# A change to a kernel

A Trainium2 kernel in raw Bass. Each change is traced through the code before it is run; then its result is given, and at the end why.

## The inputs

From the reference program:

~~~python
kernel_name = 'mk_conv_preact_d1_conv_nchw64_r2_b7154a'
_drawn_inputs = setup_inputs
def setup_inputs(seed: int=0):
    np.random.seed(seed)
    _w = jnp.asarray
    def _rec_inputs():
        import jax
        import jax.numpy as jnp
        _gk = jax.random.key(seed)
        x = -7.109e-05 + 0.9999 * jax.random.normal(jax.random.fold_in(_gk, 1), (16, 32, 128, 128), jnp.float32)
        return x
    x = _rec_inputs()
    def _L0_conv_setup():
        import jax, jax.numpy as jnp
        from jax import lax
        import numpy as np
        B, C, H, W = (16, 32, 128, 128)
        K = 3
        PAD = (K - 1) // 2
        key = jax.random.key(seed)
        ks = jax.random.split(key, 5)
        x = jax.random.normal(ks[0], (B, C, H, W), dtype=jnp.float32)
        w1 = jax.random.normal(ks[1], (C * K * K, C), dtype=jnp.float32) * 0.1
        b1 = jax.random.normal(ks[2], (C * K * K,), dtype=jnp.float32) * 0.1
        fscale = jax.random.normal(ks[3], (C,), dtype=jnp.float32) * 0.1
        conv_bias = jax.random.normal(ks[4], (C,), dtype=jnp.float32) * 0.1
        return {'x': x, 'w1': w1, 'b1': b1, 'fscale': fscale, 'conv_bias': conv_bias}
    _L0_conv_all = _L0_conv_setup()
    _L0_conv_in = {k: v for k, v in _L0_conv_all.items() if k in ('w1', 'b1', 'fscale', 'conv_bias')}
    del _L0_conv_all
    return {'x': x, 'L0_conv_w1': _L0_conv_in['w1'], 'L0_conv_b1': _L0_conv_in['b1'], 'L0_conv_fscale': _L0_conv_in['fscale'], 'L0_conv_conv_bias': _L0_conv_in['conv_bias']}
def setup_inputs(seed=0):
    import zlib
    import numpy as np
    out = dict(_drawn_inputs(seed))
    spreads = {}
    factors = {}
    for name, (base, spread) in spreads.items():
        noise = np.random.default_rng([zlib.crc32(name.encode()), seed]).standard_normal(out[name].shape)
        drawn = base * np.exp(spread * noise) if base else spread * noise
        out[name] = jnp.asarray(drawn.astype(out[name].dtype))
    for name, factor in factors.items():
        out[name] = (out[name] * factor).astype(out[name].dtype)
    return out
~~~

## The kernel

This version passes the check below. Parts that the changes do not touch are left out, as marked.

~~~python
from contextlib import ExitStack
import numpy as np
import concourse.bass as bass
from concourse import mybir
F32 = mybir.dt.float32
ALU = mybir.AluOpType
ACT = mybir.ActivationFunctionType
AX_X = mybir.AxisListType.X
B, C, H, W = 16, 32, 128, 128
TAPS = 3
PARITIES, ROWS, SLOTS = 2, 16, 4
HALF = ROWS * SLOTS
PARTS = PARITIES * HALF
GROUPS = C // SLOTS
STEP = ROWS - 2
BLOCKS = (H - 2) // STEP
COLS = W // PARITIES
STRIDE = COLS + 2
SPAN = BLOCKS * COLS
PAIRED = 7
HALVED = BLOCKS - PAIRED
BANK = 512
BANKS = 2
START = BANK - PAIRED * COLS
END = BANK + HALVED * COLS
LAID = BLOCKS * STRIDE
CONV_TILES = 3
WARM = 240
START_AHEAD = 3
PIECES = ((0, 1), (1, BLOCKS))
IMAGE = H * W
EPS = 1e-5
TINY = 1e-18
SETS = TAPS * TAPS
MATRICES = GROUPS * TAPS
TRIPLES = HALF // TAPS
XBUFS, OBUFS = 5, 2
LOADS = 2
STORES = 2
FIRST_LOADS = 8
PAIR = 2
PAIRS = GROUPS // PAIR
BIASES = TAPS * C + TAPS
INPUTS = BIASES + SLOTS
NEVER = -1e30
_AT = {}
_N = 0
# ... lines 48 to 51 left out
CONST_COLS = _N
def place():
    p = np.arange(PARTS)
    return p // HALF, p % HALF // SLOTS, p % SLOTS
def phases():
    _, row, slot = place()
    return (row + slot) % TAPS
# ... lines 59 to 64 left out
    def put(name, value):
        a, b = _AT[name]
        c[:value.shape[0], a:b] = value.reshape(value.shape[0], -1)
# ... lines 68 to 73 left out
    centre = np.zeros((PARTS, GROUPS, TAPS, TAPS), np.float32)
# ... lines 75 to 77 left out
    spread = np.zeros((PARTS, INPUTS), np.float32)
# ... lines 79 to 101 left out
    gate = np.stack([fscale.reshape(SLOTS, GROUPS)[slot], conv_bias.reshape(SLOTS, GROUPS)[slot]], axis=1)
# ... lines 103 to 108 left out
        rows = v[:, :, :, STEP * k:STEP * k + ROWS]
        laid[:, :, :, :, :, k, 1:1 + COLS] = rows.transpose(0, 5, 3, 1, 2, 4)
    for k in range(PAIRED, BLOCKS):
        rows = w[:, :, :, STEP * k:STEP * k + ROWS].transpose(0, 3, 1, 2, 4)
# ... lines 113 to 120 left out
        first = 0 if k == 0 else 1
        last = ROWS if k == BLOCKS - 1 else ROWS - 1
        rows = slice(STEP * k + first, STEP * k + last)
# ... lines 124 to 129 left out
def build(nc, x, w1r, gate, const, out):
    with ExitStack() as ctx:
        def sb(name, shape, dt=F32):
            return ctx.enter_context(nc.sbuf_tensor(name, shape, dt))
        def ps(name, shape):
            return ctx.enter_context(nc.psum_tensor(name, shape, F32))
        def sem(name):
            return ctx.enter_context(nc.semaphore(name))
        cst = sb("cst", [PARTS, CONST_COLS])
        w1s = sb("w1s", [PARTS, GROUPS * SETS * SLOTS])
        gates = sb("gates", [PARTS, 2, GROUPS])
        ones = sb("ones", [PARTS, GROUPS * 2])
        minus_half = sb("minus_half", [PARTS, GROUPS])
        eps = sb("eps", [PARTS, GROUPS])
# ... lines 144 to 151 left out
        def const_of(name):
            a, b = _AT[name]
            return cst[:, a:b]
# ... lines 155 to 158 left out
        pieces = sb("pieces", [PARTS, 2, GROUPS, len(PIECES), 6])
        row_stats = sb("row_stats", [PARTS, 2, GROUPS, 2])
        shift = sb("shift", [PARTS, 2, 2, GROUPS])
        moments = sb("moments", [PARTS, 2, GROUPS])
        square = sb("square", [PARTS, GROUPS])
        dev_mean = sb("dev_mean", [PARTS, GROUPS])
# ... lines 165 to 167 left out
        inv_std = sb("inv_std", [PARTS, 2, GROUPS])
# ... lines 169 to 171 left out
        neg_f = factors[:, 0]
        def neg_mean_of(j):
            return shift[:, j % 2, 1]
        avg = sb("avg", [PARTS, GROUPS])
        avg_cols = sb("avg_cols", [PARTS, INPUTS])
        avg_rows = sb("avg_rows", [INPUTS, PARTS])
        sig = sb("sig", [PARTS, GROUPS * SETS, SLOTS + 1])
        less_one = sb("less_one", [PARTS, GROUPS * SETS])
        tap = sb("tap", [PARTS, GROUPS, SETS])
        conv_ps = ps("conv_ps", [128, CONV_TILES, BANKS * BANK])
        stat_ps = ps("stat_ps", [128, 512])
        dyn_ps = ps("dyn_ps", [128, 512])
        band_ps = dyn_ps[:, 320:320 + HALF]
        mean_ps = stat_ps[:, 0:GROUPS]
        zstats_ps = stat_ps[:, GROUPS:3 * GROUPS]
        avg_ps = stat_ps[0:INPUTS, 128:128 + PARTS]
        first_loaded = [sem(f"first_loaded{k}") for k in range(FIRST_LOADS)]
        x_loaded = [[sem(f"x_loaded{b}_{h}") for h in range(LOADS)] for b in range(XBUFS)]
        outs_free = [sem(f"outs_free{b}") for b in range(OBUFS)]
        gates_loaded = sem("gates_loaded")
        weights_loaded = sem("weights_loaded")
        consts_loaded = sem("consts_loaded")
        ones_set = sem("ones_set")
# ... lines 195 to 199 left out
        inv_ready = sem("inv_ready")
        last_columns_set = sem("last_columns_set")
        pieces_done = sem("pieces_done")
        counted_ready = sem("counted_ready")
        rows_done = sem("rows_done")
        mean_half = sem("mean_half")
        mean_done = sem("mean_done")
        neg_mean_ready = sem("neg_mean_ready")
        dev_ready = sem("dev_ready")
        square_ready = sem("square_ready")
        moments_ready = sem("moments_ready")
        zstats_half = sem("zstats_half")
        zstats_done = sem("zstats_done")
        zstats_copied = sem("zstats_copied")
        r_ready = sem("r_ready")
# ... lines 215 to 219 left out
        centres_filled = sem("centres_filled")
# ... lines 221 to 223 left out
        avg_ready = sem("avg_ready")
        avg_cols_ready = sem("avg_cols_ready")
# ... lines 226 to 230 left out
        less_one_ready = sem("less_one_ready")
        tap_ready = sem("tap_ready")
# ... lines 233 to 243 left out
        def at_least(eng, s, value):
            if value > 0:
                eng.wait_ge(s, value)
        def matrix_steps(images):
            return 0 if images == 0 else 1 + PAIRS + 2 * (images - 1)
        def wait_for_x(eng, i, g):
            if i == 0:
                per = GROUPS // FIRST_LOADS
                eng.wait_ge(first_loaded[g // per], 16)
            else:
                eng.wait_ge(x_loaded[i % XBUFS][g // (GROUPS // LOADS)], 16 * (i // XBUFS + (i % XBUFS > 0)))
        @block.sync
        def _(sp):
            def load(i):
                per = GROUPS // LOADS
                for h in range(LOADS):
                    if i >= XBUFS:
                        sp.wait_ge(product_ready, GROUPS * (i - XBUFS) + per * (h + 1))
                        sp.wait_ge(linear_ready, GROUPS * (i - XBUFS) + per * (h + 1))
                    sp.dma_start(xs[:, i % XBUFS, per * h:per * (h + 1)].rearrange("p g k w -> p (g k w)"),
                                 x[i][:, per * h * LAID:per * (h + 1) * LAID]).then_inc(x_loaded[i % XBUFS][h], 16)
            def load_first():
                per = GROUPS // FIRST_LOADS
                for k in range(FIRST_LOADS):
                    sp.dma_start(xs[:, 0, per * k:per * (k + 1)].rearrange("p g k w -> p (g k w)"),
                                 x[0][:, per * k * LAID:per * (k + 1) * LAID]).then_inc(first_loaded[k], 16)
            def store(i, first, count):
                sp.dma_start(out[i][:, first * SPAN:(first + count) * SPAN],
                             outs[:, i % OBUFS, first:first + count].rearrange("p g n -> p (g n)")
                             ).then_inc(outs_free[i % OBUFS], 16)
            load_first()
            sp.dma_start(cst[:], const).then_inc(consts_loaded, 16)
            sp.dma_start(gates[:].rearrange("p a g -> p (a g)"), gate).then_inc(gates_loaded, 16)
            sp.dma_start(w1s[:], w1r).then_inc(weights_loaded, 16)
            for i in range(1, XBUFS):
                load(i)
            for i in range(B - 1):
                per = PAIRS // STORES
                for h in range(STORES):
                    sp.wait_ge(out_ready, PAIRS * i + per * (h + 1))
                    store(i, h * per * PAIR, per * PAIR)
                if i + XBUFS < B:
                    load(i + XBUFS)
            for k in range(PAIRS - 1):
                sp.wait_ge(out_ready, PAIRS * (B - 1) + k + 1)
                store(B - 1, k * PAIR, PAIR)
            for k in range(PAIR):
                sp.wait_ge(last_ready, k + 1)
                store(B - 1, (PAIRS - 1) * PAIR + k, 1)
            sp.wait_ge(outs_free[0], 16 * STORES * (B // 2))
            sp.wait_ge(outs_free[1], 16 * STORES * (B // 2 - 1) + 16 * (PAIRS - 1 + PAIR))
        @block.tensor
        def _(pe):
            TOP, BOTTOM = slice(0, HALF), slice(HALF, PARTS)
            def average(rows, cols):
                return const_of("average")[rows, cols]
            def mean_even(j):
                pe.wait_ge(rows_done, j + 1)
                for cols in (TOP, BOTTOM):
                    nc.tensor.matmul(stat_ps[cols, 0:GROUPS], average(TOP, cols), row_stats[TOP, j % 2, :, 0],
                                     start=True, stop=False).then_inc(mean_half, 1)
            def mean_odd(j):
                pe.wait_ge(mean_half, 2 * (j - 1))
                for cols in (TOP, BOTTOM):
                    nc.tensor.matmul(stat_ps[cols, 0:GROUPS], average(BOTTOM, cols), row_stats[BOTTOM, j % 2, :, 0],
                                     start=False, stop=True).then_inc(mean_done, 1)
            def spread_even(j):
                pe.wait_ge(moments_ready, j + 1)
                for cols in (TOP, BOTTOM):
                    nc.tensor.matmul(stat_ps[cols, GROUPS:3 * GROUPS], average(TOP, cols),
                                     moments[TOP].rearrange("p a g -> p (a g)"),
                                     start=True, stop=False).then_inc(zstats_half, 1)
            def spread_odd(j):
                pe.wait_ge(zstats_half, 2 * (j - 1))
                for cols in (TOP, BOTTOM):
                    nc.tensor.matmul(stat_ps[cols, GROUPS:3 * GROUPS], average(BOTTOM, cols),
                                     moments[BOTTOM].rearrange("p a g -> p (a g)"),
                                     start=False, stop=True).then_inc(zstats_done, 1)
            def mean_whole(j):
                pe.wait_ge(rows_done, j + 1)
                nc.tensor.matmul(mean_ps, const_of("average"), row_stats[:, j % 2, :, 0],
                                 start=True, stop=True).then_inc(mean_done, 1)
            def spread_whole(j):
                pe.wait_ge(moments_ready, j + 1)
                nc.tensor.matmul(zstats_ps, const_of("average"), moments[:].rearrange("p a g -> p (a g)"),
                                 start=True, stop=True).then_inc(zstats_done, 1)
            def averages_whole(j):
                pe.wait_ge(avg_cols_ready, j + 1)
                nc.tensor.matmul(avg_ps, avg_cols[TOP], const_of("phase")[TOP],
                                 start=True, stop=True).then_inc(avg_rows_done, 1)
            def dynamics_whole(j):
                pe.wait_ge(constants_set, 1)
                pe.wait_ge(avg_rows_ready, j + 1)
                nc.tensor.matmul(dyn_ps[:, 0:GROUPS * SETS * SLOTS], avg_rows[:], w1s[0:INPUTS],
                                 start=True, stop=True).then_inc(dyn_done, 1)
            def averages(j):
                pe.wait_ge(avg_cols_ready, j + 1)
                for outs_of in (slice(0, HALF), slice(HALF, INPUTS)):
                    nc.tensor.matmul(stat_ps[outs_of, 128:128 + PARTS], avg_cols[TOP, outs_of], const_of("phase")[TOP],
                                     start=True, stop=True).then_inc(avg_rows_done, 1)
            def dynamics_first(j):
                at_least(pe, matrices_ready, matrix_steps(j))
                pe.wait_ge(avg_rows_ready, j + 1)
                for cols in (TOP, BOTTOM):
                    nc.tensor.matmul(dyn_ps[cols, 0:GROUPS * SETS * SLOTS], avg_rows[TOP, cols], w1s[TOP],
                                     start=True, stop=False).then_inc(dyn_half, 1)
            def dynamics_second(j):
                pe.wait_ge(dyn_half, 2 * j)
                for cols in (TOP, BOTTOM):
                    nc.tensor.matmul(dyn_ps[cols, 0:GROUPS * SETS * SLOTS], avg_rows[HALF:INPUTS, cols], w1s[HALF:INPUTS],
                                     start=False, stop=True).then_inc(dyn_done, 1)
            def tile(i, g, half):
                return conv_ps[half, (GROUPS * i + g) % CONV_TILES]
            def paired(i, g, given, taken, k, shift, start, stop):
                at = (TAPS * g + k) * HALF
                return nc.tensor.matmul(tile(i, g, taken)[:, START:BANK], taps[given, i % 2, at:at + HALF],
                                        xs[given, i % XBUFS, g, 0:PAIRED, 1 + shift:1 + shift + COLS],
                                        start=start, stop=stop)
            def halved(i, g, half, k, shift, start, stop):
                at = (TAPS * g + k) * HALF
                return nc.tensor.matmul(tile(i, g, half)[:, BANK:END], taps[half, i % 2, at:at + HALF],
                                        xs[half, i % XBUFS, g, PAIRED:BLOCKS, 1 + shift:1 + shift + COLS],
                                        start=start, stop=stop)
            def across_first(i, g):
                paired(i, g, TOP, BOTTOM, 2, 0, True, False)
                paired(i, g, BOTTOM, TOP, 0, 0, True, False)
            def across_second(i, g):
                paired(i, g, TOP, BOTTOM, 0, 1, False, False).then_inc(to_odd_done, 1)
                paired(i, g, BOTTOM, TOP, 2, -1, False, False).then_inc(to_even_done, 1)
            def own_halves(i, g):
                halved(i, g, TOP, 1, 0, True, False)
                halved(i, g, BOTTOM, 1, 0, True, False)
                halved(i, g, TOP, 2, -1, False, False)
                halved(i, g, BOTTOM, 0, -1, False, False)
                halved(i, g, TOP, 0, 1, False, True)
                halved(i, g, BOTTOM, 2, 1, False, True)
            def own_parity(i, g):
                n = GROUPS * i + g
                pe.wait_ge(to_even_done, n + 1)
                paired(i, g, TOP, TOP, 1, 0, False, True).then_inc(even_done, 1)
                pe.wait_ge(to_odd_done, n + 1)
                paired(i, g, BOTTOM, BOTTOM, 1, 0, False, True).then_inc(odd_done, 1)
            def chain(i, at):
                j = i + 1
                if j < B:
                    if at == 5:
                        averages(j)
                    if at == 7:
                        dynamics_first(j)
                    if at == 8:
                        dynamics_second(j)
                    if at == 0 and j > 1:
                        spread_odd(j)
                j = i + 2
                if j < B:
                    if at == 11:
                        mean_even(j)
                    if at == 12:
                        mean_odd(j)
                    if at == 15:
                        spread_even(j)
            def keep_warm(weights, moving, count):
                for _ in range(count):
                    nc.tensor.matmul(conv_ps[:, CONV_TILES - 1, BANK:BANK + WARM], weights, moving, start=True, stop=True)
            first = xs[:, 0, 0].rearrange("p k w -> p (k w)")
            pe.wait_ge(first_loaded[0], 16)
            for g in range(GROUPS - 1):
                at_least(pe, pieces_done, g)
                keep_warm(first[:, 0:PARTS], first[:, 0:WARM], 1)
            pe.wait_ge(consts_loaded, 16)
            still = (const_of("average"), cst[:, 0:WARM])
            mean_whole(0)
            keep_warm(*still, 1)
            spread_whole(0)
            keep_warm(*still, 4)
            pe.wait_ge(last_columns_set, 1)
            averages_whole(0)
            pe.wait_ge(weights_loaded, 16)
            dynamics_whole(0)
            mean_whole(1)
            keep_warm(*still, 3)
            spread_whole(1)
            tiles = [(i, g) for i in range(B) for g in range(GROUPS)]
            for n, (i, g) in enumerate(tiles):
                chain(i, 2 * g)
                if i == 0 and g % PAIR == 0:
                    pe.wait_ge(matrices_ready, 1 + g // PAIR + 1)
                if i > 0 and g == 0:
                    pe.wait_ge(matrices_ready, matrix_steps(i + 1))
                pe.wait_ge(centred_ready, n + 1)
                at_least(pe, product_ready, n - CONV_TILES + 1)
                across_first(i, g)
# ... lines 436 to 442 left out
        def _(dve):
            def bn(j, g):
                wait_for_x(dve, j, g)
                for k, (a, b) in enumerate(PIECES):
                    ins = nc.vector.bn_stats(pieces[:, j % 2, g, k, :], xs[:, j % XBUFS, g, a:b, 1:1 + COLS])
                ins.then_inc(pieces_done, 1)
            def rows(j):
                dve.wait_ge(pieces_done, GROUPS * (j + 1))
                dve.wait_ge(counted_ready, j + 1)
                for g in range(GROUPS):
                    ins = nc.vector.bn_aggr(row_stats[:, j % 2, g, :], pieces[:, j % 2, g].rearrange("p h s -> p (h s)"))
                ins.then_inc(rows_done, 1)
            def own_taps(j):
                dve.wait_ge(sig_ready, j + 1)
                nc.vector.tensor_reduce(less_one[:], sig[:], AX_X, ALU.add).then_inc(less_one_ready, 1)
                dve.wait_ge(roots_ready, j + 1)
                dve.wait_ge(less_one_ready, j + 1)
                nc.vector.tensor_tensor(tap[:], less_one[:].rearrange("p (g t) -> p g t", g=GROUPS),
                                        roots[:, 1].unsqueeze(2).to_broadcast([PARTS, GROUPS, SETS]),
                                        ALU.mult).then_inc(tap_ready, 1)
            def kept_of(j):
                return taps[:, j % 2].rearrange("p (g k m) -> p g k m", k=TAPS, m=HALF)
            def whole_triples(j, first, last):
                shape = [PARTS, last - first, TAPS, TRIPLES, TAPS]
                values = tap[:, first:last].rearrange("p g (k q) -> p g k q", q=TAPS)
                nc.vector.tensor_tensor(
                    kept_of(j)[:, first:last, :, 0:TRIPLES * TAPS].rearrange("p g k (a q) -> p g k a q", q=TAPS),
                    band_ps[:, 0:TRIPLES * TAPS].rearrange("p (a q) -> p a q", q=TAPS).unsqueeze(1).unsqueeze(1).to_broadcast(shape),
                    values.unsqueeze(3).to_broadcast(shape), ALU.mult).then_inc(matrices_ready, 1)
            def last_column(j):
                values = tap[:].rearrange("p g (k q) -> p g k q", q=TAPS)
                nc.vector.tensor_tensor(
                    kept_of(j)[:, :, :, HALF - 1],
                    band_ps[:, HALF - 1:HALF].unsqueeze(1).to_broadcast([PARTS, GROUPS, TAPS]),
                    values[:, :, :, (HALF - 1) % TAPS], ALU.mult).then_inc(matrices_ready, 1)
            def matrices(j):
                dve.wait_ge(tap_ready, j + 1)
                at_least(dve, even_done, GROUPS * (j - 1))
                at_least(dve, odd_done, GROUPS * (j - 1))
                whole_triples(j, 0, GROUPS)
                last_column(j)
            def first_matrices():
                dve.wait_ge(tap_ready, 1)
                last_column(0)
                for k in range(PAIRS):
                    whole_triples(0, PAIR * k, PAIR * (k + 1))
            def product(i, g):
                n = GROUPS * i + g
                if g == 0:
                    dve.wait_ge(beta_ready, i + 1)
                    at_least(dve, outs_free[i % OBUFS], 16 * STORES * (i // OBUFS))
                dve.wait_ge(even_done, n + 1)
                dve.wait_ge(odd_done, n + 1)
                nc.vector.scalar_tensor_tensor(
                    out=outs[:, i % OBUFS, g].rearrange("p (k w) -> p k w", w=COLS),
                    in0=xs[:, i % XBUFS, g, :, 1:1 + COLS], scalar=beta[:, i % 2, g:g + 1],
                    in1=conv_ps[:, n % CONV_TILES, START:END].rearrange("p (k w) -> p k w", w=COLS),
                    op0=ALU.add, op1=ALU.mult).then_inc(product_ready, 1)
            def add_last(g):
                dve.wait_ge(product_ready, GROUPS * (B - 1) + g + 1)
                dve.wait_ge(linear_ready, GROUPS * (B - 1) + g + 1)
                tile = outs[:, (B - 1) % OBUFS, g]
                nc.vector.tensor_tensor(tile, tile, linear[:, g], ALU.add).then_inc(last_ready, 1)
            for g in range(GROUPS):
                bn(0, g)
            dve.wait_ge(consts_loaded, 16)
            nc.vector.tensor_copy(band_ps, const_of("band")).then_inc(constants_set, 1)
            rows(0)
            nc.vector.tensor_copy(avg_cols[:, TAPS * C:], const_of("spread")[:, TAPS * C:]).then_inc(last_columns_set, 1)
            bn(1, 0)
            bn(1, 1)
            dve.wait_ge(neg_f_ready, 1)
            nc.vector.reciprocal(inv_neg_f[:], neg_f).then_inc(inv_ready, 1)
            nc.vector.tensor_copy(sig[:, :, SLOTS], const_of("centre")).then_inc(centres_filled, 1)
            for g in range(2, GROUPS):
                bn(1, g)
            rows(1)
            bn(2, 0)
            dve.wait_ge(centres_filled, 1)
            own_taps(0)
            first_matrices()
            for g in range(1, START_AHEAD):
                bn(2, g)
            ahead = [(j, g) for j in range(2, B) for g in range(GROUPS)][START_AHEAD:]
            def bn_next(count=1):
                for j, g in ahead[:count]:
                    bn(j, g)
                del ahead[:count]
            for i in range(B):
                nxt, stats = i + 1 < B, i + 2 < B
                product(i, 0)
                bn_next(2 if i == 0 else 1)
                product(i, 1)
                bn_next(3 if i == 0 else 1)
                product(i, 2)
                bn_next()
                if stats:
                    rows(i + 2)
                product(i, 3)
                if nxt:
                    own_taps(i + 1)
                bn_next()
                product(i, 4)
                if nxt:
                    matrices(i + 1)
                bn_next()
                product(i, 5)
                bn_next()
                product(i, 6)
                bn_next()
                if i == B - 1:
                    add_last(GROUPS - 2)
                product(i, 7)
                bn_next()
            add_last(GROUPS - 1)
        @block.scalar
        def _(act):
            act.wait_ge(ones_set, 1)
            nc.scalar.activation(warm[:], ones[:, 0:1], ACT.Sigmoid).then_inc(table_loaded, 1)
            act.wait_ge(table_loaded, 1)
            def negative_mean(j):
                act.wait_ge(mean_done, j + 1 if j < 2 else 2 * j)
                nc.scalar.activation(neg_mean_of(j), mean_ps, ACT.Identity, scale=-1.0).then_inc(neg_mean_ready, 1)
            def fill_margins(j):
                act.wait_ge(neg_mean_ready, j + 1)
                for g in range(0, GROUPS, GROUPS // (FIRST_LOADS if j == 0 else LOADS)):
                    wait_for_x(act, j, g)
                between = xs[:, j % XBUFS].rearrange("p g k w -> p g (k w)")[:, :, STRIDE - 1:STRIDE * PAIRED + STRIDE - 1]
                between = between.rearrange("p g (k w) -> p g k w", w=STRIDE)[:, :, :, 0:2]
                nc.scalar.activation(between, neg_mean_of(j).unsqueeze(2).unsqueeze(3).to_broadcast(
                    [PARTS, GROUPS, PAIRED, 2]), ACT.Identity, scale=-1.0).then_inc(margins_ready, 1)
                nc.scalar.activation(xs[:, j % XBUFS, :, 0:BLOCKS:BLOCKS - 1, 0], neg_mean_of(j).unsqueeze(2).to_broadcast(
                    [PARTS, GROUPS, 2]), ACT.Identity, scale=-1.0).then_inc(margins_ready, 1)
            def centre(j, g):
                act.wait_ge(margins_ready, 2 * (j + 1))
                wait_for_x(act, j, g)
                whole = xs[:, j % XBUFS, g].rearrange("p k w -> p (k w)")
                nc.scalar.activation(whole, whole, ACT.Identity, bias=shift[:, j % 2, 1, g:g + 1]).then_inc(centred_ready, 1)
            def copy_stats(j):
                act.wait_ge(zstats_done, j + 1 if j < 2 else 2 * j)
                nc.scalar.activation(numbers[:, j % 2, VAR], zstats_ps[:, GROUPS:], ACT.Identity,
                                     bias=eps[:, 0:1]).then_inc(zstats_copied, 1)
                nc.scalar.activation(dev_mean[:], zstats_ps[:, 0:GROUPS], ACT.Identity).then_inc(zstats_copied, 1)
            def copy_averages(j):
                act.wait_ge(avg_rows_done, 2 * j + 1)
                nc.scalar.activation(avg_rows[:], avg_ps, ACT.Identity).then_inc(avg_rows_ready, 1)
            def sigmoid(j):
                act.wait_ge(dyn_done, 2 * j + 1)
                at_least(act, less_one_ready, j)
                nc.scalar.activation(sig[:, :, 0:SLOTS], dyn_ps[:, 0:GROUPS * SETS * SLOTS].rearrange("p (a c) -> p a c", c=SLOTS),
                                     ACT.Sigmoid).then_inc(sig_ready, 1)
            def linear_part(i, g):
                n = GROUPS * i + g
                if g == 0:
                    act.wait_ge(gain_ready, i + 1)
                if g % PAIR == 0:
                    at_least(act, out_ready, PAIRS * (i - 1) + g // PAIR + 1)
                act.wait_ge(centred_ready, n + 1)
                nc.scalar.activation(linear[:, g], xs[:, i % XBUFS, g, :, 1:1 + COLS], ACT.Identity,
                                     bias=slope[:, i % 2, 1, g:g + 1], scale=slope[:, i % 2, 0, g:g + 1]).then_inc(linear_ready, 1)
            def count(j):
                act.wait_ge(consts_loaded, 16)
                act.wait_ge(pieces_done, GROUPS * (j + 1))
                nc.scalar.activation(pieces[:, j % 2, :, 1], pieces[:, j % 2, :, 1], ACT.Identity,
                                     scale=const_of("counts")).then_inc(counted_ready, 1)
            count(0)
            negative_mean(0)
            fill_margins(0)
            centre(0, 0)
            copy_stats(0)
            for g in range(1, 5):
                centre(0, g)
            copy_averages(0)
            count(1)
            centre(0, 5)
            sigmoid(0)
            negative_mean(1)
            fill_margins(1)
            centre(0, 6)
            copy_stats(1)
            centre(0, 7)
            for i in range(B):
                nxt, stats = i + 1 < B, i + 2 < B
                for g in range(GROUPS):
                    if nxt and g == 1 and i > 0:
                        copy_stats(i + 1)
                    if nxt and g == 4:
                        copy_averages(i + 1)
                    if nxt and g == 6:
                        sigmoid(i + 1)
                    if stats and g == 6:
                        count(i + 2)
                    linear_part(i, g)
                    if nxt:
                        centre(i + 1, g)
                if stats:
                    negative_mean(i + 2)
                    fill_margins(i + 2)
        @block.gpsimd
        def _(pool):
            nc.gpsimd.memset(ones[:], 1.0).then_inc(ones_set, 1)
            nc.gpsimd.memset(minus_half[:], -0.5).then_inc(ones_set, 1)
            nc.gpsimd.memset(eps[:], EPS).then_inc(ones_set, 1)
            nc.gpsimd.memset(shift[:, :, 0], -1.0).then_inc(ones_set, 1)
            pool.wait_ge(gates_loaded, 16)
            nc.gpsimd.tensor_scalar(neg_fs[:], gates[:, 0], -1.0, None, ALU.mult).then_inc(sides_ready, 1)
            nc.gpsimd.tensor_scalar(above[:], gates[:, 0], TINY, None, ALU.is_ge).then_inc(sides_ready, 1)
            nc.gpsimd.tensor_scalar(below[:], gates[:, 0], -TINY, None, ALU.is_le).then_inc(sides_ready, 1)
            pool.wait_ge(sides_ready, 3)
            nc.gpsimd.tensor_tensor(usable[:], above[:], below[:], ALU.add).then_inc(usable_ready, 1)
            pool.wait_ge(usable_ready, 1)
            nc.gpsimd.tensor_tensor(neg_fs[:], neg_fs[:], usable[:], ALU.mult).then_inc(parts_ready, 1)
            nc.gpsimd.tensor_scalar(stand_in[:], usable[:], TINY, -TINY, ALU.mult, ALU.add).then_inc(parts_ready, 1)
            pool.wait_ge(parts_ready, 2)
            nc.gpsimd.tensor_tensor(neg_f, neg_fs[:], stand_in[:], ALU.add).then_inc(neg_f_ready, 1)
            pool.wait_ge(ones_set, 4)
            pool.wait_ge(consts_loaded, 16)
            pool.wait_ge(neg_f_ready, 1)
            pool.wait_ge(inv_ready, 1)
            def fill_sides():
                nc.gpsimd.tensor_tensor(neg_fcb[:], neg_f, gates[:, 1], ALU.mult).then_inc(factors_ready, 1)
                for k in range(2):
                    nc.gpsimd.tensor_copy(numbers[:, k, CB], gates[:, 1]).then_inc(sides_filled, 1)
                pool.wait_ge(factors_ready, 1)
                nc.gpsimd.tensor_tensor(factors[:, 1], neg_fcb[:], ones[:, 0:GROUPS], ALU.add).then_inc(sides_filled, 1)
                pool.wait_ge(sides_filled, 3)
            def deviation(j):
                pool.wait_ge(zstats_copied, 2 * (j + 1))
                nc.gpsimd.tensor_tensor(inv_std[:, j % 2], numbers[:, j % 2, VAR], minus_half[:], ALU.pow).then_inc(r_ready, 1)
            def second_moments(j):
                pool.wait_ge(rows_done, j + 1)
                pool.wait_ge(neg_mean_ready, j + 1)
                nc.gpsimd.tensor_tensor(moments[:, 0], row_stats[:, j % 2, :, 0], neg_mean_of(j),
                                        ALU.add).then_inc(dev_ready, 1)
                pool.wait_ge(dev_ready, j + 1)
                nc.gpsimd.tensor_tensor(square[:], moments[:, 0], moments[:, 0], ALU.mult).then_inc(square_ready, 1)
                pool.wait_ge(square_ready, j + 1)
                nc.gpsimd.tensor_tensor(moments[:, 1], row_stats[:, j % 2, :, 1], square[:], ALU.add).then_inc(moments_ready, 1)
            def average_columns(j):
                pool.wait_ge(r_ready, j + 1)
                nc.gpsimd.tensor_tensor(avg[:], dev_mean[:], inv_std[:, j % 2], ALU.mult).then_inc(avg_ready, 1)
                pool.wait_ge(avg_ready, j + 1)
                nc.gpsimd.tensor_tensor(avg_cols[:, 0:TAPS * C].rearrange("p (a g) -> p a g", g=GROUPS),
                                        const_of("spread")[:, 0:TAPS * C].rearrange("p (a g) -> p a g", g=GROUPS),
                                        avg[:].unsqueeze(1).to_broadcast([PARTS, TAPS * SLOTS, GROUPS]),
                                        ALU.mult).then_inc(avg_cols_ready, 1)
            def scales(j):
                n = numbers[:, j % 2]
                r = inv_std[:, j % 2].unsqueeze(1).to_broadcast([PARTS, 2, GROUPS])
                nc.gpsimd.tensor_tensor(n[:, G1:GP + 1], factors[:], r, ALU.mult).then_inc(g1_ready, 1)
                pool.wait_ge(g1_ready, j + 1)
                at_least(pool, tap_ready, j)
                nc.gpsimd.tensor_tensor(roots[:], n[:, VAR:G1 + 1], r, ALU.mult).then_inc(roots_ready, 1)
                nc.gpsimd.tensor_tensor(slope[:, j % 2], n[:, GP:CB + 1], shift[:, j % 2], ALU.subtract).then_inc(gain_ready, 1)
                pool.wait_ge(roots_ready, j + 1)
                nc.gpsimd.tensor_tensor(beta[:, j % 2], roots[:, 0], inv_neg_f[:], ALU.mult).then_inc(beta_ready, 1)
            def add_pair(i, k):
                n = GROUPS * i + PAIR * (k + 1)
                pool.wait_ge(product_ready, n)
                pool.wait_ge(linear_ready, n)
                tile = outs[:, i % OBUFS, PAIR * k:PAIR * (k + 1)].rearrange("p g n -> p (g n)")
                nc.gpsimd.tensor_tensor(tile, tile, linear[:, PAIR * k:PAIR * (k + 1)].rearrange("p g n -> p (g n)"),
                                        ALU.add).then_inc(out_ready, 1)
            fill_sides()
            second_moments(0)
            deviation(0)
            average_columns(0)
            scales(0)
            second_moments(1)
            deviation(1)
            average_columns(1)
            for i in range(B):
                nxt, stats = i + 1 < B, i + 2 < B
                if nxt:
                    scales(i + 1)
                add_pair(i, 0)
                add_pair(i, 1)
                if stats:
                    second_moments(i + 2)
                add_pair(i, 2)
                if stats:
                    deviation(i + 2)
                    average_columns(i + 2)
                if i < B - 1:
                    add_pair(i, 3)
def kernel(x, L0_conv_w1, L0_conv_b1, L0_conv_fscale, L0_conv_conv_bias):
    from concourse import bacc
    from concourse.bass_utils import run_bass_kernel_spmd
    w1r, gate = lay_out_weights(np.asarray(L0_conv_w1), np.asarray(L0_conv_b1), np.asarray(L0_conv_fscale),
                                np.asarray(L0_conv_conv_bias))
    arrays = {"x": lay_out_image(np.asarray(x)), "w1r": w1r, "gate": gate, "const": constants()}
    nc = bacc.Bacc("TRN2", target_bir_lowering=False, num_devices=1)
    ins = [nc.dram_tensor(n, a.shape, mybir.dt.from_np(a.dtype), kind="ExternalInput").ap() for n, a in arrays.items()]
    out = nc.dram_tensor("out", (B, PARTS, GROUPS * SPAN), F32, kind="ExternalOutput").ap()
    build(nc, *ins, out)
    return gather_image(run_bass_kernel_spmd(nc, [arrays], core_ids=[0]).results[0]["out"])
~~~

## The check

Each version is built for the chip and then run in the instruction-level simulator with its race detector on. The run must end, and the outputs must be finite and agree with the reference within bounds. A version can fail by a data race, a semaphore race, a deadlock, NaN or inf, wrong values, a read of memory that it has not written, or a refusal by the build. The simulator fills memory that was never written with NaN and refuses most reads of bytes that still belong to an earlier tile.

## Change 1, to the kernel above

~~~diff
--- before.py
+++ after.py
@@ -25,8 +25,7 @@
 END = BANK + HALVED * COLS
 LAID = BLOCKS * STRIDE
 CONV_TILES = 3
-WARM = 240
-START_AHEAD = 3
+WARM = 176
 PIECES = ((0, 1), (1, BLOCKS))
 IMAGE = H * W
 EPS = 1e-5
@@ -176,12 +175,12 @@
         avg_cols = sb("avg_cols", [PARTS, INPUTS])
         avg_rows = sb("avg_rows", [INPUTS, PARTS])
         sig = sb("sig", [PARTS, GROUPS * SETS, SLOTS + 1])
-        less_one = sb("less_one", [PARTS, GROUPS * SETS])
         tap = sb("tap", [PARTS, GROUPS, SETS])
         conv_ps = ps("conv_ps", [128, CONV_TILES, BANKS * BANK])
         stat_ps = ps("stat_ps", [128, 512])
         dyn_ps = ps("dyn_ps", [128, 512])
         band_ps = dyn_ps[:, 320:320 + HALF]
+        less_one = dyn_ps[:, 384:384 + GROUPS * SETS]
         mean_ps = stat_ps[:, 0:GROUPS]
         zstats_ps = stat_ps[:, GROUPS:3 * GROUPS]
         avg_ps = stat_ps[0:INPUTS, 128:128 + PARTS]
@@ -272,8 +271,8 @@
                              outs[:, i % OBUFS, first:first + count].rearrange("p g n -> p (g n)")
                              ).then_inc(outs_free[i % OBUFS], 16)
             load_first()
+            sp.dma_start(gates[:].rearrange("p a g -> p (a g)"), gate).then_inc(gates_loaded, 16)
             sp.dma_start(cst[:], const).then_inc(consts_loaded, 16)
-            sp.dma_start(gates[:].rearrange("p a g -> p (a g)"), gate).then_inc(gates_loaded, 16)
             sp.dma_start(w1s[:], w1r).then_inc(weights_loaded, 16)
             for i in range(1, XBUFS):
                 load(i)
@@ -303,7 +302,7 @@
                     nc.tensor.matmul(stat_ps[cols, 0:GROUPS], average(TOP, cols), row_stats[TOP, j % 2, :, 0],
                                      start=True, stop=False).then_inc(mean_half, 1)
             def mean_odd(j):
-                pe.wait_ge(mean_half, 2 * (j - 1))
+                pe.wait_ge(mean_half, 2 * j)
                 for cols in (TOP, BOTTOM):
                     nc.tensor.matmul(stat_ps[cols, 0:GROUPS], average(BOTTOM, cols), row_stats[BOTTOM, j % 2, :, 0],
                                      start=False, stop=True).then_inc(mean_done, 1)
@@ -314,7 +313,7 @@
                                      moments[TOP].rearrange("p a g -> p (a g)"),
                                      start=True, stop=False).then_inc(zstats_half, 1)
             def spread_odd(j):
-                pe.wait_ge(zstats_half, 2 * (j - 1))
+                pe.wait_ge(zstats_half, 2 * j)
                 for cols in (TOP, BOTTOM):
                     nc.tensor.matmul(stat_ps[cols, GROUPS:3 * GROUPS], average(BOTTOM, cols),
                                      moments[BOTTOM].rearrange("p a g -> p (a g)"),
@@ -383,31 +382,35 @@
                 paired(i, g, TOP, TOP, 1, 0, False, True).then_inc(even_done, 1)
                 pe.wait_ge(to_odd_done, n + 1)
                 paired(i, g, BOTTOM, BOTTOM, 1, 0, False, True).then_inc(odd_done, 1)
+            MEAN = {1: (0, 2), 2: (1, 0), 3: (1, 14)}
+            SPREAD = {1: (0, 5), 2: (1, 4)}
+            AVERAGES = {1: (0, 10), 2: (1, 8)}
+            DYNAMICS = {1: (0, 11), 2: (1, 10)}
             def chain(i, at):
-                j = i + 1
-                if j < B:
-                    if at == 5:
+                for j in range(i + 1, min(i + 3, B)):
+                    mean = MEAN.get(j, (j - 2, 12))
+                    spread = SPREAD.get(j, (j - 1, 0))
+                    dynamics = DYNAMICS.get(j, (j - 1, 8))
+                    if (i, at) == AVERAGES.get(j, (j - 1, 6)):
                         averages(j)
-                    if at == 7:
+                    if (i, at) == dynamics:
                         dynamics_first(j)
-                    if at == 8:
+                    if (i, at - 1) == dynamics:
                         dynamics_second(j)
-                    if at == 0 and j > 1:
+                    if (i, at) == spread:
+                        spread_even(j)
+                    if (i, at - 1) == spread:
                         spread_odd(j)
-                j = i + 2
-                if j < B:
-                    if at == 11:
+                    if (i, at) == mean:
                         mean_even(j)
-                    if at == 12:
+                    if (i, at - 1) == mean:
                         mean_odd(j)
-                    if at == 15:
-                        spread_even(j)
             def keep_warm(weights, moving, count):
                 for _ in range(count):
                     nc.tensor.matmul(conv_ps[:, CONV_TILES - 1, BANK:BANK + WARM], weights, moving, start=True, stop=True)
             first = xs[:, 0, 0].rearrange("p k w -> p (k w)")
             pe.wait_ge(first_loaded[0], 16)
-            for g in range(GROUPS - 1):
+            for g in range(GROUPS + 1):
                 at_least(pe, pieces_done, g)
                 keep_warm(first[:, 0:PARTS], first[:, 0:WARM], 1)
             pe.wait_ge(consts_loaded, 16)
@@ -420,9 +423,7 @@
             averages_whole(0)
             pe.wait_ge(weights_loaded, 16)
             dynamics_whole(0)
-            mean_whole(1)
-            keep_warm(*still, 3)
-            spread_whole(1)
+            keep_warm(*still, 4)
             tiles = [(i, g) for i in range(B) for g in range(GROUPS)]
             for n, (i, g) in enumerate(tiles):
                 chain(i, 2 * g)
@@ -447,17 +448,16 @@
                     ins = nc.vector.bn_stats(pieces[:, j % 2, g, k, :], xs[:, j % XBUFS, g, a:b, 1:1 + COLS])
                 ins.then_inc(pieces_done, 1)
             def rows(j):
-                dve.wait_ge(pieces_done, GROUPS * (j + 1))
                 dve.wait_ge(counted_ready, j + 1)
                 for g in range(GROUPS):
                     ins = nc.vector.bn_aggr(row_stats[:, j % 2, g, :], pieces[:, j % 2, g].rearrange("p h s -> p (h s)"))
                 ins.then_inc(rows_done, 1)
             def own_taps(j):
                 dve.wait_ge(sig_ready, j + 1)
-                nc.vector.tensor_reduce(less_one[:], sig[:], AX_X, ALU.add).then_inc(less_one_ready, 1)
+                nc.vector.tensor_reduce(less_one, sig[:], AX_X, ALU.add).then_inc(less_one_ready, 1)
                 dve.wait_ge(roots_ready, j + 1)
                 dve.wait_ge(less_one_ready, j + 1)
-                nc.vector.tensor_tensor(tap[:], less_one[:].rearrange("p (g t) -> p g t", g=GROUPS),
+                nc.vector.tensor_tensor(tap[:], less_one.rearrange("p (g t) -> p g t", g=GROUPS),
                                         roots[:, 1].unsqueeze(2).to_broadcast([PARTS, GROUPS, SETS]),
                                         ALU.mult).then_inc(tap_ready, 1)
             def kept_of(j):
@@ -481,11 +481,30 @@
                 at_least(dve, odd_done, GROUPS * (j - 1))
                 whole_triples(j, 0, GROUPS)
                 last_column(j)
-            def first_matrices():
-                dve.wait_ge(tap_ready, 1)
-                last_column(0)
-                for k in range(PAIRS):
+            def first_matrices(first, last):
+                for k in range(first, last):
                     whole_triples(0, PAIR * k, PAIR * (k + 1))
+            def first_count():
+                dve.wait_ge(pieces_done, GROUPS)
+                nc.vector.tensor_scalar(pieces[:, 0, :, 1], pieces[:, 0, :, 1], const_of("counts"), None,
+                                        ALU.mult).then_inc(counted_ready, 1)
+            def first_moments():
+                dve.wait_ge(rows_done, 1)
+                dve.wait_ge(neg_mean_ready, 1)
+                nc.vector.tensor_tensor(moments[:, 0], row_stats[:, 0, :, 0], neg_mean_of(0), ALU.add).then_inc(dev_ready, 1)
+                dve.wait_ge(dev_ready, 1)
+                nc.vector.tensor_tensor(square[:], moments[:, 0], moments[:, 0], ALU.mult).then_inc(square_ready, 1)
+                dve.wait_ge(square_ready, 1)
+                nc.vector.tensor_tensor(moments[:, 1], row_stats[:, 0, :, 1], square[:], ALU.add).then_inc(moments_ready, 1)
+            def first_averages():
+                dve.wait_ge(zstats_copied, 2)
+                dve.wait_ge(r_ready, 1)
+                nc.vector.tensor_tensor(avg[:], dev_mean[:], inv_std[:, 0], ALU.mult).then_inc(avg_ready, 1)
+                dve.wait_ge(avg_ready, 1)
+                nc.vector.tensor_tensor(avg_cols[:, 0:TAPS * C].rearrange("p (a g) -> p a g", g=GROUPS),
+                                        const_of("spread")[:, 0:TAPS * C].rearrange("p (a g) -> p a g", g=GROUPS),
+                                        avg[:].unsqueeze(1).to_broadcast([PARTS, TAPS * SLOTS, GROUPS]),
+                                        ALU.mult).then_inc(avg_cols_ready, 1)
             def product(i, g):
                 n = GROUPS * i + g
                 if g == 0:
@@ -506,54 +525,61 @@
             for g in range(GROUPS):
                 bn(0, g)
             dve.wait_ge(consts_loaded, 16)
+            first_count()
+            rows(0)
             nc.vector.tensor_copy(band_ps, const_of("band")).then_inc(constants_set, 1)
-            rows(0)
             nc.vector.tensor_copy(avg_cols[:, TAPS * C:], const_of("spread")[:, TAPS * C:]).then_inc(last_columns_set, 1)
-            bn(1, 0)
-            bn(1, 1)
+            nc.vector.tensor_copy(sig[:, :, SLOTS], const_of("centre")).then_inc(centres_filled, 1)
+            first_moments()
             dve.wait_ge(neg_f_ready, 1)
             nc.vector.reciprocal(inv_neg_f[:], neg_f).then_inc(inv_ready, 1)
-            nc.vector.tensor_copy(sig[:, :, SLOTS], const_of("centre")).then_inc(centres_filled, 1)
-            for g in range(2, GROUPS):
+            for g in range(4):
                 bn(1, g)
-            rows(1)
-            bn(2, 0)
+            first_averages()
+            for g in range(4, GROUPS):
+                bn(1, g)
             dve.wait_ge(centres_filled, 1)
             own_taps(0)
-            first_matrices()
-            for g in range(1, START_AHEAD):
-                bn(2, g)
-            ahead = [(j, g) for j in range(2, B) for g in range(GROUPS)][START_AHEAD:]
+            dve.wait_ge(tap_ready, 1)
+            last_column(0)
+            first_matrices(0, 2)
+            rows(1)
+            first_matrices(2, PAIRS)
+            ahead = [(j, g) for j in range(2, B) for g in range(GROUPS)]
             def bn_next(count=1):
                 for j, g in ahead[:count]:
                     bn(j, g)
                 del ahead[:count]
+            def own_matrices(j):
+                own_taps(j)
+                matrices(j)
             for i in range(B):
                 nxt, stats = i + 1 < B, i + 2 < B
                 product(i, 0)
-                bn_next(2 if i == 0 else 1)
+                bn_next(2 if i < 2 else 1)
                 product(i, 1)
-                bn_next(3 if i == 0 else 1)
+                bn_next(2 if i < 2 else 1)
                 product(i, 2)
+                bn_next(2 if i < 2 else 1)
+                product(i, 3)
                 bn_next()
-                if stats:
+                if stats and i > 0:
                     rows(i + 2)
-                product(i, 3)
-                if nxt:
-                    own_taps(i + 1)
-                bn_next()
                 product(i, 4)
                 if nxt:
-                    matrices(i + 1)
+                    own_matrices(i + 1)
                 bn_next()
                 product(i, 5)
-                bn_next()
+                if i == 0:
+                    rows(2)
+                else:
+                    bn_next()
                 product(i, 6)
                 bn_next()
                 if i == B - 1:
                     add_last(GROUPS - 2)
                 product(i, 7)
-                bn_next()
+                bn_next(2 if i == 1 else 1)
             add_last(GROUPS - 1)
         @block.scalar
         def _(act):
@@ -561,7 +587,7 @@
             nc.scalar.activation(warm[:], ones[:, 0:1], ACT.Sigmoid).then_inc(table_loaded, 1)
             act.wait_ge(table_loaded, 1)
             def negative_mean(j):
-                act.wait_ge(mean_done, j + 1 if j < 2 else 2 * j)
+                act.wait_ge(mean_done, 2 * j + 1)
                 nc.scalar.activation(neg_mean_of(j), mean_ps, ACT.Identity, scale=-1.0).then_inc(neg_mean_ready, 1)
             def fill_margins(j):
                 act.wait_ge(neg_mean_ready, j + 1)
@@ -579,7 +605,7 @@
                 whole = xs[:, j % XBUFS, g].rearrange("p k w -> p (k w)")
                 nc.scalar.activation(whole, whole, ACT.Identity, bias=shift[:, j % 2, 1, g:g + 1]).then_inc(centred_ready, 1)
             def copy_stats(j):
-                act.wait_ge(zstats_done, j + 1 if j < 2 else 2 * j)
+                act.wait_ge(zstats_done, 2 * j + 1)
                 nc.scalar.activation(numbers[:, j % 2, VAR], zstats_ps[:, GROUPS:], ACT.Identity,
                                      bias=eps[:, 0:1]).then_inc(zstats_copied, 1)
                 nc.scalar.activation(dev_mean[:], zstats_ps[:, 0:GROUPS], ACT.Identity).then_inc(zstats_copied, 1)
@@ -605,7 +631,6 @@
                 act.wait_ge(pieces_done, GROUPS * (j + 1))
                 nc.scalar.activation(pieces[:, j % 2, :, 1], pieces[:, j % 2, :, 1], ACT.Identity,
                                      scale=const_of("counts")).then_inc(counted_ready, 1)
-            count(0)
             negative_mean(0)
             fill_margins(0)
             centre(0, 0)
@@ -613,29 +638,31 @@
             for g in range(1, 5):
                 centre(0, g)
             copy_averages(0)
-            count(1)
             centre(0, 5)
             sigmoid(0)
+            centre(0, 6)
+            centre(0, 7)
+            count(1)
             negative_mean(1)
             fill_margins(1)
-            centre(0, 6)
-            copy_stats(1)
-            centre(0, 7)
+            COPY_STATS, COPY_AVERAGES, SIGMOID = {0: 2, 1: 3}, {1: 5}, {0: 5, 1: 7}
             for i in range(B):
                 nxt, stats = i + 1 < B, i + 2 < B
                 for g in range(GROUPS):
-                    if nxt and g == 1 and i > 0:
+                    if nxt and g == COPY_STATS.get(i, 1):
                         copy_stats(i + 1)
-                    if nxt and g == 4:
+                    if nxt and g == COPY_AVERAGES.get(i, 4):
                         copy_averages(i + 1)
-                    if nxt and g == 6:
+                    if stats and i > 0 and g == 6:
+                        count(i + 2)
+                    if nxt and g == SIGMOID.get(i, 6):
                         sigmoid(i + 1)
-                    if stats and g == 6:
-                        count(i + 2)
                     linear_part(i, g)
                     if nxt:
                         centre(i + 1, g)
                 if stats:
+                    if i == 0:
+                        count(2)
                     negative_mean(i + 2)
                     fill_margins(i + 2)
         @block.gpsimd
@@ -658,7 +685,6 @@
             pool.wait_ge(ones_set, 4)
             pool.wait_ge(consts_loaded, 16)
             pool.wait_ge(neg_f_ready, 1)
-            pool.wait_ge(inv_ready, 1)
             def fill_sides():
                 nc.gpsimd.tensor_tensor(neg_fcb[:], neg_f, gates[:, 1], ALU.mult).then_inc(factors_ready, 1)
                 for k in range(2):
@@ -704,9 +730,9 @@
                 nc.gpsimd.tensor_tensor(tile, tile, linear[:, PAIR * k:PAIR * (k + 1)].rearrange("p g n -> p (g n)"),
                                         ALU.add).then_inc(out_ready, 1)
             fill_sides()
-            second_moments(0)
             deviation(0)
-            average_columns(0)
+            pool.wait_ge(inv_ready, 1)
+            pool.wait_ge(avg_cols_ready, 1)
             scales(0)
             second_moments(1)
             deviation(1)
@@ -717,9 +743,11 @@
                     scales(i + 1)
                 add_pair(i, 0)
                 add_pair(i, 1)
-                if stats:
+                if stats and i > 0:
                     second_moments(i + 2)
                 add_pair(i, 2)
+                if i == 0:
+                    second_moments(2)
                 if stats:
                     deviation(i + 2)
                     average_columns(i + 2)
~~~

### Trace

1. The diff, in order.
   - Constants: WARM goes from 240 to 176, and START_AHEAD is dropped.
   - less_one moves from SBUF to dyn_ps columns 384 to 456.
   - The gates DMA is issued before cst.
   - mean_odd and spread_odd wait for 2*j. chain gets tables of positions, and mean/spread of image 1 become split halves inside the tile loop.
   - keep_warm runs GROUPS + 1 times. The `mean_whole(1)`/`spread_whole(1)` calls go.
   - rows drops its pieces_done wait. less_one is used as an AP.
   - DVE takes over count, second moments and averages of image 0. The bn order and own_matrices change.
   - ACT: the waits become 2*j + 1; count(0) goes; copy_stats, copy_averages, sigmoid and count move.
   - GpSimd: inv_ready is awaited later, second_moments(0) and average_columns(0) go, and second_moments(2) moves.

2. less_one in PSUM. Dynamics use columns 0 to 288, the band 320 to 384, less_one 384 to 456 of 512, so nothing overlaps. VectorE may write fp32 to PSUM, and the tap product has one PSUM input (less_one) and one SBUF input (roots). Could PE write the bank meanwhile? `at_least(pe, matrices_ready, matrix_steps(j))` holds dynamics_first(j) until matrices of j-1 are complete, after less_one's last read. ACT's sigmoid read ends before `dve.wait_ge(sig_ready, j + 1)`. dynamics_whole(0) waits for constants_set, after the band copy. Closed.

3. keep_warm. It reads xs[:, 0, 0] before mean_whole(0), and ACT rewrites that buffer only after mean_done. The Trainium skill's TensorE page states that matmuls start and complete in program order, so mean_done covers those reads. The output is tile 2, second bank, columns 0 to 176, before tile n = 2 is used. Closed.

4. Counts. mean_done is 1 after image 0 and gains 2 per later image: image 1 ends at 3, image 2 at 5, image 15 at 31, which equals 2*j + 1. zstats_done counts the same. mean_half is 2 after image 1, 4 after image 2 and 30 after image 15, so 2*j fits.

5. chain positions. Image 0: mean(1) at 2 and 3, spread(1) at 5 and 6, averages(1) at 10, dynamics(1) at 11 and 12. Image 1: mean(2) 0/1, spread(2) 4/5, averages(2) 8, dynamics(2) 10/11, mean(3) 14/15. Image 2: spread(3) 0/1, averages(3) 6, dynamics(3) 8/9, mean(4) 12/13. No start=True of another group in stat_ps falls between an even and an odd half. The odd chain calls are in the lines left out after across_first; the former positions 5, 7, 11 and 15 needed them.

6. Does ACT read stat_ps while PE writes it? mean(2) follows dynamics_first(1), which waited for avg_rows_ready 2. spread waits for moments_ready, hence neg_mean_ready. averages wait for avg_cols_ready, hence zstats_copied. Mean(3) and mean(4) likewise follow dynamics. Ordered.

7. bn schedule. In image 0 the counts are 2, 2, 2, 1, 1, so all eight bn(2, g) precede rows(2); two of image 3 follow. In image 1, 2 + 2 + 2 + 1 finish image 3 and do bn(4, 0) before rows(3). Total after image 1: 22; at rows(4), 26 against 24 needed. bn(4, 0) reuses pieces slot 0 after rows(2); bn(5, 0) reuses slot 1 after rows(3). rows needs no direct pieces_done wait, since ACT's count waits for 8(j + 1) before incrementing counted_ready.

8. Can this block for ever? Before the loop, ACT's negative_mean(1) needs PE's chain(0, 3), which needs rows(1); DVE reaches that after count(1), which ACT issues first. copy_stats(1) at g = 2 needs spread(1) at (0, 6), gated by second_moments(1), which GpSimd runs before its loop. copy_averages(1) needs averages(1) at tile 5, and tile 4 needs only product_ready 2. rows(2) waits for count(2), which ACT reaches with no product dependence. rows(3) waits for count(3) at ACT g = 6; copy_averages(2) before it needs tile 12's chain, and tile 11 needs product_ready 9 while 12 are done. sigmoid(2) at g = 7 needs tile 13, with product_ready 11 of 13. No cycle appears in the printed waits.

9. Semaphores with two incrementing engines. counted_ready gets 1 from DVE, then ACT's count(1) only after pieces_done 16, later on DVE than rows(0). dev_ready, square_ready, moments_ready, avg_ready and avg_cols_ready get 1 from DVE; GpSimd continues after `pool.wait_ge(avg_cols_ready, 1)`. Each increment is ordered.

10. Waits that left with the removed GpSimd blocks. r_ready for scales(0) is covered: DVE waits for it before avg_cols_ready, which GpSimd awaits. dev_mean is rewritten by copy_stats(1) after the chain through second_moments(1), hence after DVE's read.

11. The other carried ordering concerns eps. Writer: `nc.gpsimd.memset(eps[:], EPS).then_inc(ones_set, 1)`, the third memset. Reader: ACT's copy_stats(0), `bias=eps[:, 0:1]`. ACT itself waits only for `ones_set, 1`, the first memset. Before the change, its zstats_done wait led through PE's moments_ready to GpSimd's second_moments(0), issued after `pool.wait_ge(ones_set, 4)`. Is there still a path?

12. Following it back: copy_stats(0) waits for zstats_done 1; spread_whole(0) waits for moments_ready 1; that now comes from DVE's first_moments. DVE's waits up to there are first_loaded, pieces_done, consts_loaded, counted_ready 1 (its own), rows_done, neg_mean_ready, dev_ready and square_ready. neg_mean_ready comes from ACT, through mean_done, PE and rows_done. PE's own earlier waits are loads and pieces_done. SP's loads wait for nothing here. `dve.wait_ge(neg_f_ready, 1)`, the first DVE wait on GpSimd work, stands after first_moments. No edge leads from the third memset to the read. In time the memset is probably long finished, but nothing orders the pair.

13. Weighing. The PSUM placement of less_one, the schedule and the counts hold. minus_half is read by GpSimd after its own ones_set 4 wait, and the shift columns ACT uses are disjoint from the memset ones. The eps read for image 0 lost its only ordering when second moments of image 0 moved to DVE. A detector working from semaphore order should report the SBUF access pair at the first copy_stats, before any output exists. The forecast is a data race; the remaining doubt is whether the detector relies on order rather than observed time.

Verdict before the run: it fails with a data race (chance of passing: 21 in 100).

### Result

The version failed with a data race.

~~~text
RaceCondition: Single-core race (core 0)
READ(eps) without proper synchronization with prior op WRITE(eps) which is Pool instruction #7, but this READ is only synchronized with Pool instructions through #5.
Prior Instruction I-4789 :  PL Memset out=[dt.float32@eps_set:[[8, 128], [1, 8]]] mode=Const constant=925353388  update:S[ones_set]++1
Current Instruction I-3796 : ACT Activation wait:S[zstats_done]>=1 out=[dt.float32@numbers_set:[[64, 128], [1, 8]]] in=[dt.float32@stat_ps_set+16:[[512, 128], [1, 8]], dt.float32@eps_set:[[8, 128], [1, 1]], 1, 0] func=ActivationFunctionType.Identity  update:S[zstats_copied]++1
~~~

## Trying a fix

Steps 11 and 12 found this: ACT's `copy_stats(0)`, waiting for `zstats_done` 1, reads `eps` written by Pool #7, while ACT is ordered only through #5, its `ones_set` 1 wait. `moments_ready` 1 now comes from DVE, so ACT must await `ones_set` 4 itself.

~~~diff
--- before.py
+++ after.py
@@ -584,5 +584,5 @@
         @block.scalar
         def _(act):
-            act.wait_ge(ones_set, 1)
+            act.wait_ge(ones_set, 4)
             nc.scalar.activation(warm[:], ones[:, 0:1], ACT.Sigmoid).then_inc(table_loaded, 1)
             act.wait_ge(table_loaded, 1)
~~~

All four memsets now precede every later ACT instruction, so the first `eps` read has a direct edge, and later reads follow it in program order. The memsets are the first Pool instructions and wait for nothing, so no cycle can arise; exactly four increments exist. The other edges moved with image 0's work run through `avg_cols_ready`, `inv_ready` or `neg_mean_ready`. What remains is a race or block hidden behind the first report, perhaps in the rearranged schedule or left-out lines. Chance of passing: 88 in 100.

The patched version passed the check.

The run confirms that the wait for all four memsets cures the fault; the patched version was not run on a chip. The first ACT instruction, the sigmoid on `warm`, gives up overlapping the last three memsets. "ACT must await `ones_set` 4 itself" is too strong: 3 already covers `eps`, the third memset, and a DVE wait for `ones_set` 3 before `first_moments()` raises `moments_ready` would also restore the path. Neither was run. The list of the other moved edges leaves out `zstats_copied` 2 and `r_ready` 1, for which DVE waits in `first_averages()`.

## Why change 1 failed

The deciding rule, from the Trainium skill's overview, is that engines run independently and only semaphores order them. Before the change, `second_moments(0)` on GpSimd followed `pool.wait_ge(ones_set, 4)` and carried that order to ACT. A chip has no order for this pair either. The memset has no wait before it and the read follows loads and statistics, so stale bytes are improbable there.

The trace in hindsight. The forecast of a data race was right, and for the reported cause: steps 11 and 12 are the deciding ones, and they hold.

Step 8 is false where it says count(2) is one "which ACT reaches with no product dependence". ACT first issues `copy_averages(1)` and `sigmoid(1)`. The latter needs `dynamics_second(1)` at tile 6, so PE must pass tile 5, which waits for product_ready 3. Six products precede `rows(2)` on DVE, so the conclusion of no cycle stands. Step 7 gives ACT's `count` as the reason for every `rows`; for image 0 the count is DVE's own `first_count()`, which also waits for `pieces_done` 8, so that conclusion stands too.

Steps 5 and 8 rest on the left-out odd `chain` calls. The result settles step 13's doubt: the checker goes by semaphore order. The patched version, which differs in that one wait, also supports the conclusions of steps 2 to 10 under the simulator.

To carry over. When work moves to another engine, trace each write that the old path ordered to every reader, and check that a semaphore path reaches past that particular write. A wait for 1 on a semaphore raised by four memsets covers only the first.
